# A change to a kernel

A Trainium2 kernel in Tile. Each change is traced through the code before it is run; then its result is given, and at the end why.

## The reference

~~~python
import numpy as np
import jax
import jax.numpy as jnp
def _softmax(x, axis=-1):
    return jax.nn.softmax(x, axis=axis)
def _gelu(x):
    return jax.nn.gelu(x, approximate=True)
def _silu(x):
    return jax.nn.silu(x)
def _sigmoid(x):
    return jax.nn.sigmoid(x)
def _layernorm(x, axis=-1, eps=1e-5):
    m = jnp.mean(x, axis=axis, keepdims=True)
    v = jnp.var(x, axis=axis, keepdims=True)
    return (x - m) / jnp.sqrt(v + eps)
def _scatter_add(tgt, idx, src, axis=0):
    return tgt.at[idx].add(src)
def _segment_sum(src, seg, n):
    return jax.ops.segment_sum(src, seg, n)
kernel_name = 'mk_adj_preln_d2_adj_256_2c36fb'
def setup_inputs(seed: int = 0):
    np.random.seed(seed)
    _w = jnp.asarray
    def _rec_inputs():
        import jax
        import jax.numpy as jnp
        _gk = jax.random.key(seed)
        x = -0.0005207 + 1.001 * jax.random.normal(jax.random.fold_in(_gk, 1), (16, 1024, 256), jnp.float32)
        _a = jax.random.bernoulli(jax.random.fold_in(_gk, 2), 0.015625, (16, 1024, 1024))
        _a = jnp.logical_or(_a, jnp.swapaxes(_a, -1, -2))
        _a = jnp.logical_or(_a, jnp.eye(1024, dtype=bool))
        adj = _a.astype(jnp.int32)
        return x, adj
    x, adj = _rec_inputs()
    def _L0_gnn_setup():
        import jax, jax.numpy as jnp
        import numpy as np
        B, N, D, H = (4, 2048, 256, 8)
        HD = D // H
        DFF = 4 * D
        EPS = 1e-05
        def layer_norm(x, gamma, beta):
            mu = jnp.mean(x, axis=-1, keepdims=True)
            var = jnp.mean(jnp.square(x - mu), axis=-1, keepdims=True)
            return (x - mu) * jax.lax.rsqrt(var + EPS) * gamma + beta
        key = jax.random.key(seed)
        ks = jax.random.split(key, 10)
        x = jax.random.normal(ks[0], (B, N, D), dtype=jnp.float32)
        adj = jax.random.randint(ks[1], (B, N, N), 0, 2).astype(jnp.int32)
        idx = jnp.arange(N)
        adj = adj.at[:, idx, idx].set(1)
        gamma1 = 1.0 + 0.02 * jax.random.normal(ks[2], (D,), dtype=jnp.float32)
        beta1 = 0.02 * jax.random.normal(ks[3], (D,), dtype=jnp.float32)
        gamma2 = 1.0 + 0.02 * jax.random.normal(ks[4], (D,), dtype=jnp.float32)
        beta2 = 0.02 * jax.random.normal(ks[5], (D,), dtype=jnp.float32)
        W1 = 0.02 * jax.random.normal(ks[6], (D, DFF), dtype=jnp.float32)
        b1 = 0.01 * jax.random.normal(ks[7], (DFF,), dtype=jnp.float32)
        W2 = 0.02 * jax.random.normal(ks[8], (DFF, D), dtype=jnp.float32)
        b2 = 0.01 * jax.random.normal(ks[9], (D,), dtype=jnp.float32)
        return {'x': x, 'adj_matrix': adj, 'gamma1': gamma1, 'beta1': beta1, 'gamma2': gamma2, 'beta2': beta2, 'W1': W1, 'b1': b1, 'W2': W2, 'b2': b2}
    _L0_gnn_all = _L0_gnn_setup()
    _L0_gnn_in = {k: v for k, v in _L0_gnn_all.items() if k in ('gamma1', 'beta1', 'gamma2', 'beta2', 'W1', 'b1', 'W2', 'b2', )}
    del _L0_gnn_all
    def _L1_gnn_setup():
        import jax, jax.numpy as jnp
        import numpy as np
        B, N, F_IN, F_OUT = (1, 8192, 256, 256)
        ALPHA = 0.2
        NEG_INF = -9000000000000000.0
        key = jax.random.key(seed)
        ks = jax.random.split(key, 8)
        feat = jax.random.normal(ks[0], (B, N, F_IN), dtype=jnp.float32)
        adj = jax.random.randint(ks[1], (B, N, N), 0, 2, dtype=jnp.int32)
        s = 1.414 * (6.0 / (F_IN + F_OUT)) ** 0.5
        W = jax.random.uniform(ks[2], (F_IN, F_OUT), minval=-s, maxval=s, dtype=jnp.float32)
        a_1 = jax.random.normal(ks[3], (F_OUT, 1), dtype=jnp.float32) * 0.1
        a_2 = jax.random.normal(ks[4], (F_OUT, 1), dtype=jnp.float32) * 0.1
        a_12 = jax.random.normal(ks[5], (F_OUT, F_OUT), dtype=jnp.float32) * (1.0 / F_OUT ** 0.5)
        W_1 = jax.random.uniform(ks[6], (F_IN, F_OUT), minval=-s, maxval=s, dtype=jnp.float32)
        W_2 = jax.random.uniform(ks[7], (F_IN, F_OUT), minval=-s, maxval=s, dtype=jnp.float32)
        return {'feat': feat, 'adj': adj, 'W': W, 'a_1': a_1, 'a_2': a_2, 'a_12': a_12, 'W_1': W_1, 'W_2': W_2}
    _L1_gnn_all = _L1_gnn_setup()
    _L1_gnn_in = {k: v for k, v in _L1_gnn_all.items() if k in ('W', 'a_1', 'a_2', 'a_12', 'W_1', 'W_2', )}
    del _L1_gnn_all
    return {
        "x": x,
        "adj": adj,
        "L0_gnn_gamma1": _L0_gnn_in["gamma1"],
        "L0_gnn_beta1": _L0_gnn_in["beta1"],
        "L0_gnn_gamma2": _L0_gnn_in["gamma2"],
        "L0_gnn_beta2": _L0_gnn_in["beta2"],
        "L0_gnn_W1": _L0_gnn_in["W1"],
        "L0_gnn_b1": _L0_gnn_in["b1"],
        "L0_gnn_W2": _L0_gnn_in["W2"],
        "L0_gnn_b2": _L0_gnn_in["b2"],
        "L1_gnn_W": _L1_gnn_in["W"],
        "L1_gnn_a_1": _L1_gnn_in["a_1"],
        "L1_gnn_a_2": _L1_gnn_in["a_2"],
        "L1_gnn_a_12": _L1_gnn_in["a_12"],
        "L1_gnn_W_1": _L1_gnn_in["W_1"],
        "L1_gnn_W_2": _L1_gnn_in["W_2"],
    }
def reference(x, adj, L0_gnn_gamma1, L0_gnn_beta1, L0_gnn_gamma2, L0_gnn_beta2, L0_gnn_W1, L0_gnn_b1, L0_gnn_W2, L0_gnn_b2, L1_gnn_W, L1_gnn_a_1, L1_gnn_a_2, L1_gnn_a_12, L1_gnn_W_1, L1_gnn_W_2):
    import jax
    import jax.numpy as jnp
    def _L0_gnn_ref(x, adj_matrix, gamma1, beta1, gamma2, beta2, W1, b1, W2, b2):
        import jax, jax.numpy as jnp
        import numpy as np
        B, N, D, H = (4, 2048, 256, 8)
        HD = D // H
        DFF = 4 * D
        EPS = 1e-05
        def layer_norm(x, gamma, beta):
            mu = jnp.mean(x, axis=-1, keepdims=True)
            var = jnp.mean(jnp.square(x - mu), axis=-1, keepdims=True)
            return (x - mu) * jax.lax.rsqrt(var + EPS) * gamma + beta
        b_, n_, d_ = x.shape
        normed = layer_norm(x, gamma1, beta1)
        qkv = normed.reshape(b_, n_, H, HD).transpose(0, 2, 1, 3)
        scale = 1.0 / jnp.sqrt(jnp.asarray(HD, dtype=x.dtype))
        scores = jnp.einsum('bhqd,bhkd->bhqk', qkv, qkv) * scale
        mask = adj_matrix[:, None, :, :] > 0
        masked = jnp.where(mask, scores, -jnp.inf)
        attn = jax.nn.softmax(masked, axis=-1)
        out = jnp.einsum('bhqk,bhkd->bhqd', attn, qkv)
        out = out.transpose(0, 2, 1, 3).reshape(b_, n_, d_)
        x = x + out
        y = layer_norm(x, gamma2, beta2)
        mlp = jax.nn.gelu(y @ W1 + b1, approximate=False) @ W2 + b2
        return x + mlp
    def _L1_gnn_ref(feat, adj, W, a_1, a_2, a_12, W_1, W_2):
        import jax, jax.numpy as jnp
        import numpy as np
        B, N, F_IN, F_OUT = (1, 8192, 256, 256)
        ALPHA = 0.2
        NEG_INF = -9000000000000000.0
        h = jnp.matmul(feat, W)
        Ax = jnp.matmul(h, a_1)
        Ay = jnp.matmul(h, a_2)
        A_xy = jnp.matmul(jnp.matmul(h, a_12), jnp.swapaxes(h, 1, 2))
        logits = jnp.swapaxes(Ax, 1, 2) + Ay + A_xy
        e = jax.nn.leaky_relu(logits, negative_slope=ALPHA)
        e = jnp.where(adj > 0, e, NEG_INF)
        attention = jax.nn.softmax(e, axis=-1)
        h_prime = jnp.matmul(attention, feat)
        h_out = jnp.matmul(feat, W_1) + jnp.matmul(h_prime, W_2)
        return jax.nn.elu(h_out)
    h = jnp.maximum(_layernorm(x, axis=-1), 0.0)
    x = x + _L0_gnn_ref(h, adj, L0_gnn_gamma1, L0_gnn_beta1, L0_gnn_gamma2, L0_gnn_beta2, L0_gnn_W1, L0_gnn_b1, L0_gnn_W2, L0_gnn_b2)
    h = jnp.maximum(_layernorm(x, axis=-1), 0.0)
    x = x + _L1_gnn_ref(h, adj, L1_gnn_W, L1_gnn_a_1, L1_gnn_a_2, L1_gnn_a_12, L1_gnn_W_1, L1_gnn_W_2)
    return x
~~~

## The kernel

This version passes the check below. Parts that the changes do not touch are left out, as marked.

~~~python
import math
from contextlib import ExitStack
import concourse.bass as bass
import concourse.tile as tile
from concourse import mybir
from concourse.masks import make_identity
from concourse._compat import with_exitstack
F32 = mybir.dt.float32
BF16 = mybir.dt.bfloat16
I32 = mybir.dt.int32
AF = mybir.ActivationFunctionType
ALU = mybir.AluOpType
P = 128
EPS = 1e-5
NEG = -(2.0**53)
ALPHA = 0.2
@with_exitstack
def general_path(
    ctx: ExitStack,
    tc: tile.TileContext,
    x: bass.AP,
    adj: bass.AP,
# ... lines 23 to 37 left out
):
    nc = tc.nc
    B, N, D = x.shape
    DFF = W1.shape[1]
    H, HD = 8, D // 8
    SLOT = 64
    NT = N // P
    NPAIR = H // 2
    DC = D // P
    FC = DFF // P
    QW = 512
    NQH = N // QW
    TPH = QW // P
    SCALE = 1.0 / math.sqrt(HD)
    const = ctx.enter_context(tc.tile_pool(name="const", bufs=1))
    xp = ctx.enter_context(tc.tile_pool(name="xp", bufs=2))
    adjp = ctx.enter_context(tc.tile_pool(name="adjp", bufs=2))
    mqp = ctx.enter_context(tc.tile_pool(name="mqp", bufs=NT + 2))
    mkp = ctx.enter_context(tc.tile_pool(name="mkp", bufs=NT))
    bigp = ctx.enter_context(tc.tile_pool(name="bigp", bufs=3))
    midp = ctx.enter_context(tc.tile_pool(name="midp", bufs=5))
    rowp = ctx.enter_context(tc.tile_pool(name="rowp", bufs=5))
    tmpp = ctx.enter_context(tc.tile_pool(name="tmpp", bufs=2))
    smallp = ctx.enter_context(tc.tile_pool(name="smallp", bufs=3))
    psc = ctx.enter_context(tc.tile_pool(name="psc", bufs=3, space=bass.MemoryType.PSUM))
    psm = ctx.enter_context(tc.tile_pool(name="psm", bufs=2, space=bass.MemoryType.PSUM))
    def sc_tile(name):
        return psc.tile([P, 2, QW], F32, tag="sc", name=name)
    def ps_tile(shape, name, dtype=F32):
        return psm.tile(shape, dtype, tag="ps", name=name)
    def load_x():
        xt = xp.tile([P, NT, D], F32, tag="x", name=f"x_{b}")
        nc.sync.dma_start(xt, x[bass.ds(bi, 1)].rearrange("o (t p) d -> p (o t) d", p=P))
        return xt
    def load_mask(t):
        a = adjp.tile([P, N], I32, tag="adj", name=f"adj_{b}_{t}")
        nc.sync.dma_start(a, adj[bass.ds(bi, 1), t * P : (t + 1) * P, :].rearrange("o p k -> p (o k)"))
        m = mqp.tile([P, N], BF16, tag="mq", name=f"mq_{b}_{t}")
        nc.vector.tensor_scalar(m, a, 0.0, NEG, op0=ALU.is_le, op1=ALU.mult)
        return m
    ident = const.tile([P, P], F32, name="ident")
    make_identity(nc, ident)
    identb = const.tile([P, P], BF16, name="identb")
    nc.vector.tensor_copy(identb, ident)
    mhalf = const.tile([P, NT], F32, name="mhalf")
    nc.gpsimd.memset(mhalf, -0.5)
    def broadcast_row(src, name):
        t = const.tile([P, D], F32, name=name)
        nc.scalar.dma_start(t, bass.AP(tensor=src.tensor, offset=src.offset, ap=[[0, P], [1, D]]))
        return t
    def columns(src, n, name):
        t = const.tile([P, n], F32, name=name)
        nc.scalar.dma_start(t, bass.AP(tensor=src.tensor, offset=src.offset, ap=[[1, P], [P, n]]))
        return t
    def weight(src, name):
        k, n = src.shape
        t = const.tile([P, k // P, n], F32, name=name)
        nc.scalar.dma_start(t, src.rearrange("(c p) n -> p c n", p=P))
        return t
# ... lines 97 to 105 left out
    w2 = weight(W2, "w2")
# ... lines 107 to 110 left out
    def norm_stats(src, nt, name):
        st = smallp.tile([P, nt, nc.vector.BN_STATS_DIM], F32, tag="st", name=f"st_{name}")
        mv = smallp.tile([P, nt, nc.vector.BN_AGGR_DIM], F32, tag="mv", name=f"mv_{name}")
        for t in range(nt):
            nc.vector.bn_stats(st[:, t, :], src[:, t, :])
            nc.vector.bn_aggr(mv[:, t, :], st[:, t, :])
        ve = smallp.tile([P, nt], F32, tag="ve", name=f"ve_{name}")
        nc.vector.tensor_scalar_add(ve, mv[:, :, 1], EPS)
        rs = smallp.tile([P, nt], F32, tag="rs", name=f"rs_{name}")
        nc.gpsimd.tensor_tensor(rs, ve, mhalf[:, :nt], op=ALU.pow)
        return mv, rs
    def normalize(dst, src, mv, rs, t):
        nc.vector.tensor_scalar(
            dst, src, mv[:, t, 0:1], rs[:, t : t + 1], op0=ALU.subtract, op1=ALU.mult
        )
    b = 0
    with tc.For_i(0, B, 1) as bi:
# ... lines 128 to 130 left out
        h = midp.tile([P, NT, D], F32, tag="mid", name=f"h_{b}")
# ... lines 132 to 134 left out
        va = bigp.tile([P, NT, H, SLOT], F32, tag="big", name=f"va_{b}")
# ... lines 136 to 138 left out
        kT = bigp.tile([P, NPAIR, N], F32, tag="big", name=f"kT_{b}")
        for t in range(NT):
            nrm = tmpp.tile([P, D], F32, tag="w1", bufs=4, name=f"nrm_{b}_{t}")
# ... lines 142 to 154 left out
        qT = bigp.tile([P, NPAIR, N], F32, tag="big", name=f"qT_{b}")
        for t in range(NT):
            mx = smallp.tile([P, H], F32, tag="mx", name=f"mx_{b}_{t}")
# ... lines 158 to 181 left out
            bad = smallp.tile([P, H], F32, tag="bad", name=f"bad_{b}_{t}")
            nc.vector.tensor_scalar(bad, mx, 1.0e23, 0.0, op0=ALU.mult, op1=ALU.mult)
            qa = tmpp.tile([P, H, SLOT], F32, tag="w2", name=f"qa_{b}_{t}")
# ... lines 185 to 193 left out
        for kt in range(NT):
# ... lines 195 to 197 left out
            m = mkp.tile([P, N], BF16, tag="mk", name=f"mk_{b}_{kt}")
            nc.scalar.copy(m, pt.rearrange("p t q -> p (t q)"))
            mk.append(m)
        def scores(pr, qh, kt):
            sc = sc_tile(f"s2_{b}_{pr}_{qh}_{kt}")
            qs = slice(qh * QW, (qh + 1) * QW)
            for j in range(2):
                nc.tensor.matmul(sc[:, j, :], identb, mk[kt][:, qs], start=True, stop=False)
            for j in range(2):
                r = j * SLOT
                nc.tensor.matmul(
                    sc[:, j, :],
                    kT[r : r + HD + 1, pr, kt * P : (kt + 1) * P],
                    qT[r : r + HD + 1, pr, qs],
                    start=False,
                    stop=True,
                )
            e = rowp.tile([P, 2, QW], F32, tag="row", name=f"e_{b}_{pr}_{qh}_{kt}")
            nc.scalar.activation(e, sc, AF.Exp, scale=SCALE)
            return e
        o_ps = {}
        def weigh(pr, qh, kt, e):
            if kt == 0:
                o_ps[pr, qh] = ps_tile([P, QW], f"o_{b}_{pr}_{qh}")
            o = o_ps[pr, qh]
            for j in range(2):
                nc.tensor.matmul(
                    o[j * SLOT : (j + 1) * SLOT, :],
                    va[:, kt, 2 * pr + j, :],
                    e[:, j, :],
                    start=(kt == 0),
                    stop=(kt == NT - 1),
                )
            if kt < NT - 1:
                return
            os = tmpp.tile([P, QW], F32, tag="w2", name=f"os_{b}_{pr}_{qh}")
            nc.vector.tensor_copy(os, o)
            pt = ps_tile([P, TPH, 2, SLOT], f"pto_{b}_{pr}_{qh}")
            for t in range(TPH):
                nc.tensor.transpose(
                    pt[:, t].rearrange("p j s -> p (j s)"), os[:, t * P : (t + 1) * P], ident
                )
            rl = smallp.tile([P, TPH, 2], F32, tag="rl", name=f"rl_{b}_{pr}_{qh}")
            nc.vector.reciprocal(rl, pt[:, :, :, HD])
            ot = tmpp.tile([P, TPH, 2, HD], F32, tag="w1", bufs=4, name=f"ot_{b}_{pr}_{qh}")
            nc.vector.tensor_mul(
                ot, pt[:, :, :, :HD], rl.unsqueeze(3).to_broadcast([P, TPH, 2, HD])
            )
            hs = h[:, qh * TPH : (qh + 1) * TPH, pr * 2 * HD : (pr + 1) * 2 * HD]
            nc.gpsimd.tensor_add(hs, hs, ot.rearrange("p t j d -> p t (j d)"))
        units = [(pr, qh, kt) for pr in range(NPAIR) for qh in range(NQH) for kt in range(NT)]
        before = None
# ... lines 250 to 256 left out
        for qh in range(NQH):
            y = rowp.tile([P, TPH, D], F32, tag="row", name=f"y_{b}_{qh}")
            yT = midp.tile([P, DC, QW], F32, tag="mid", name=f"yT_{b}_{qh}")
            for t in range(TPH):
                normalize(y[:, t, :], h[:, qh * TPH + t, :], mv, rs, qh * TPH + t)
            for dc in range(DC):
                pt = ps_tile([P, TPH, P], f"pty_{b}_{qh}_{dc}")
                for t in range(TPH):
                    nc.tensor.transpose(pt[:, t, :], y[:, t, dc * P : (dc + 1) * P], ident)
# ... lines 266 to 273 left out
            for t in range(qh * TPH, (qh + 1) * TPH):
                nc.gpsimd.tensor_add(h[:, t, :], h[:, t, :], b2r)
                nc.gpsimd.tensor_add(xt[:, t, :], xt[:, t, :], h[:, t, :])
            hid = bigp.tile([P, FC, QW], F32, tag="big", name=f"hid_{b}_{qh}")
            for f0 in range(0, FC, 2):
# ... lines 279 to 291 left out
            for t in range(TPH):
                po = ps_tile([P, D], f"po_{b}_{qh}_{t}")
                for f in range(FC):
                    nc.tensor.matmul(
                        po,
                        hid[:, f, t * P : (t + 1) * P],
                        w2[:, f, :],
                        start=(f == 0),
                        stop=(f == FC - 1),
# ... lines 301 to 304 left out
        fT = midp.tile([P, DC, N], F32, tag="mid", name=f"fT_{b}")
        for qh in range(NQH):
            ft = rowp.tile([P, TPH, D], F32, tag="row", name=f"ft_{b}_{qh}")
            for t in range(TPH):
                normalize(ft[:, t, :], xt[:, qh * TPH + t, :], mv, rs, qh * TPH + t)
            for dc in range(DC):
                pt = ps_tile([P, TPH, P], f"ptf_{b}_{qh}_{dc}")
                for t in range(TPH):
                    nc.tensor.transpose(pt[:, t, :], ft[:, t, dc * P : (dc + 1) * P], ident)
# ... lines 314 to 316 left out
        hT = midp.tile([P, DC, N], F32, tag="mid", name=f"hT_{b}")
        tT = midp.tile([P, DC, N], F32, tag="mid", name=f"tT_{b}")
        def project(dst, wt, src, name, bias=None):
            for oc in range(DC):
                pp = sc_tile(f"{name}_{b}_{oc}")
                for dc in range(DC):
                    for qh in range(NQH):
                        nc.tensor.matmul(
                            pp[:, qh, :],
                            wt[:, dc, oc * P : (oc + 1) * P],
                            src[:, dc, qh * QW : (qh + 1) * QW],
                            start=(dc == 0),
                            stop=(dc == DC - 1),
                        )
                pf = pp.rearrange("p c q -> p (c q)")
                if bias is None:
                    nc.scalar.copy(dst[:, oc, :], pf)
                else:
                    nc.vector.tensor_scalar_add(dst[:, oc, :], pf, bias[:, oc : oc + 1])
        project(hT, wl, fT, "phT")
        project(tT, wa, hT, "ptT", a1c)
        pay = ps_tile([P, NT], f"pay_{b}")
        for t in range(NT):
            for dc in range(DC):
# ... lines 341 to 347 left out
        ay = smallp.tile([P, NT], F32, tag="ay", name=f"ay_{b}")
        nc.vector.tensor_copy(ay, pay)
        gw = midp.tile([P, NT, D], F32, tag="mid", name=f"gw_{b}")
        for t0 in range(0, NT, 2):
            pg = ps_tile([P, 2, D], f"pg_{b}_{t0}")
            for t in range(t0, t0 + 2):
                for dc in range(DC):
# ... lines 355 to 362 left out
        def logits(t):
# ... lines 364 to 373 left out
            e = rowp.tile([P, N], F32, tag="row", name=f"e1_{b}_{t}")
# ... lines 375 to 377 left out
            m1 = smallp.tile([P, 3], F32, tag="m1", name=f"m1_{b}_{t}")
# ... lines 379 to 386 left out
            l1 = smallp.tile([P, 2], F32, tag="l1", name=f"l1_{b}_{t}")
            nc.scalar.activation(e, e, AF.Exp, bias=m1[:, 2:3], accum_out=l1[:, 0:1])
            nc.vector.reciprocal(l1[:, 1:2], l1[:, 0:1])
            return e, l1
        def attend(t, e, l1):
            pt = sc_tile(f"ptp_{b}_{t}").rearrange("p c (k q) -> p (c k) q", q=P)
            for kt in range(NT):
                nc.tensor.transpose(pt[:, kt, :], e[:, kt * P : (kt + 1) * P], ident)
            pT = rowp.tile([P, NT, P], F32, tag="row", name=f"pT_{b}_{t}")
            nc.scalar.copy(pT[:, : NT // 2], pt[:, : NT // 2])
            nc.vector.tensor_copy(pT[:, NT // 2 :], pt[:, NT // 2 :])
            pf = ps_tile([P, D], f"pf_{b}_{t}")
            for dc in range(DC):
                nc.tensor.matmul(
# ... lines 401 to 406 left out
            z = tmpp.tile([P, D], F32, tag="w1", bufs=4, name=f"z_{b}_{t}")
            nc.scalar.copy(z, pf)
            pa = ps_tile([P, D], f"pa_{b}_{t}")
            for kt in range(NT):
                nc.tensor.matmul(
# ... lines 412 to 414 left out
            en = tmpp.tile([P, D], F32, tag="w1", bufs=4, name=f"en_{b}_{t}")
# ... lines 416 to 418 left out
            nc.vector.scalar_tensor_tensor(z, z, 0.0, en, op0=ALU.max, op1=ALU.add)
            nc.gpsimd.tensor_add(z, z, xt[:, t, :])
            nc.sync.dma_start(out[bass.ds(bi, 1), t * P : (t + 1) * P, :].rearrange("o p d -> p (o d)"), z)
        before = None
        for t in range(NT):
# ... lines 424 to 449 left out
):
    nc = tc.nc
    B, N, D = x.shape
    DFF = W1.shape[1]
    H, HD = 8, D // 8
    GH = 4
    NG = H // GH
    NT = N // P
    DC = D // P
    FC = DFF // P
    QW = 512
    NQH = N // QW
    TPH = QW // P
    CW = 256
    NCH = N // CW
    TPC = CW // P
    SCALE = 1.0 / math.sqrt(HD)
    pool = lambda name, bufs, **kw: ctx.enter_context(tc.tile_pool(name=name, bufs=bufs, **kw))
    const = pool("const", 1)
    xap = pool("xap", 2)
    xbp = pool("xbp", NT + 2)
    adjp = pool("adjp", 2)
    mqp = pool("mqp", 2)
    mkp = pool("mkp", 2)
    hp = pool("hp", 2)
    vp = pool("vp", 2)
    midp = pool("midp", 3)
    ep = pool("ep", 4)
    lp1 = pool("lp1", 2)
    tmpp = pool("tmpp", 2)
    smallp = pool("smallp", 3)
    psc = pool("psc", 1, space=bass.MemoryType.PSUM)
    pso = pool("pso", 1, space=bass.MemoryType.PSUM)
    psm = pool("psm", 2, space=bass.MemoryType.PSUM)
    def ps_tile(shape, name, dtype=F32):
        return psm.tile(shape, dtype, tag="ps", name=name)
    def load_mask(b, t, tag, bufs):
        m = mqp.tile([P, N], BF16, tag=tag, bufs=bufs, name=f"{tag}_{b}_{t}")
        for c in range(0, N, QW):
            a = adjp.tile([P, QW], I32, tag="adj", name=f"adj_{tag}_{b}_{t}_{c}")
            nc.sync.dma_start(a, adj[b, t * P : (t + 1) * P, c : c + QW])
            nc.vector.tensor_scalar(m[:, c : c + QW], a, 0.0, NEG, op0=ALU.is_le, op1=ALU.mult)
        return m
    ident = const.tile([P, P], F32, name="ident")
    make_identity(nc, ident)
    identb = const.tile([P, P], BF16, name="identb")
    nc.vector.tensor_copy(identb, ident)
    ones = const.tile([P, HD], F32, name="ones")
    nc.gpsimd.memset(ones, 1.0)
    mhalf = const.tile([P, NT], F32, name="mhalf")
    nc.gpsimd.memset(mhalf, -0.5)
    def broadcast_row(src, name):
        t = const.tile([P, D], F32, name=name)
        nc.scalar.dma_start(t, bass.AP(tensor=src.tensor, offset=src.offset, ap=[[0, P], [1, D]]))
        return t
    def columns(src, n, name):
        t = const.tile([P, n], F32, name=name)
        nc.scalar.dma_start(t, bass.AP(tensor=src.tensor, offset=src.offset, ap=[[1, P], [P, n]]))
        return t
    def weight(src, name, pad=0):
        k, n = src.shape
        t = const.tile([P, k // P, n + pad], F32, name=name)
        nc.scalar.dma_start(t[:, :, :n], src.rearrange("(c p) n -> p c n", p=P))
        return t
    g1 = broadcast_row(gamma1, "g1")
    be1 = broadcast_row(beta1, "be1")
# ... lines 516 to 521 left out
    w1 = weight(W1, "w1")
    w2 = weight(W2, "w2")
    wo1 = weight(W_1, "wo1")
    wo2 = weight(W_2, "wo2", pad=2)
    wm = const.tile([P, DC, D], F32, name="wm")
    w_a1 = const.tile([P, DC], F32, name="w_a1")
    def staged(src, name):
        t = ep.tile([P, DC, D], F32, tag="e", name=name)
        nc.scalar.dma_start(t, src.rearrange("(c p) n -> p c n", p=P))
        return t
    def transposed(src, name):
        dst = ep.tile([P, DC, D], F32, tag="e", name=name)
        for oc in range(DC):
            pt = ps_tile([P, DC, P], f"p_{name}_{oc}")
            for ic in range(DC):
                nc.tensor.transpose(pt[:, ic, :], src[:, ic, oc * P : (oc + 1) * P], ident)
            nc.vector.tensor_copy(dst[:, oc, :], pt.rearrange("p c q -> p (c q)"))
        return dst
    def product(dst, lhs, rhs, n, name):
        for oc in range(DC):
            pp = ps_tile([P, n], f"p_{name}_{oc}")
            for kc in range(DC):
                nc.tensor.matmul(
                    pp,
                    lhs[:, kc, oc * P : (oc + 1) * P],
                    rhs[:, kc, :n],
                    start=(kc == 0),
                    stop=(kc == DC - 1),
                )
            nc.vector.tensor_copy(dst[:, oc, :], pp)
    wT = transposed(staged(W, "wl"), "wT")
    waT = transposed(staged(a_12, "wa"), "waT")
    wb = ep.tile([P, DC, D], F32, tag="e", name="wb")
# ... lines 555 to 557 left out
    product(wo2[:, :, D : D + 1], wT, a2c.unsqueeze(2), 1, "w_a2")
    nc.gpsimd.memset(wo2[:, :, D + 1 : D + 2], 0.0)
    def norm_stats(srcs, name):
        nt = len(srcs)
        st = smallp.tile([P, nt, nc.vector.BN_STATS_DIM], F32, tag="st", name=f"st_{name}")
        mv = smallp.tile([P, nt, nc.vector.BN_AGGR_DIM], F32, tag="mv", name=f"mv_{name}")
        for t in range(nt):
            nc.vector.bn_stats(st[:, t, :], srcs[t])
            nc.vector.bn_aggr(mv[:, t, :], st[:, t, :])
        ve = smallp.tile([P, nt], F32, tag="ve", name=f"ve_{name}")
        nc.vector.tensor_scalar_add(ve, mv[:, :, 1], EPS)
        rs = smallp.tile([P, nt], F32, tag="rs", name=f"rs_{name}")
        nc.gpsimd.tensor_tensor(rs, ve, mhalf[:, :nt], op=ALU.pow)
        return mv, rs
    def normalize(dst, src, mv, rs, t):
        nc.vector.tensor_scalar(
            dst, src, mv[:, t, 0:1], rs[:, t : t + 1], op0=ALU.subtract, op1=ALU.mult
        )
    hs = {}
    def prologue(b, st):
        h = hs[b] = hp.tile([P, NT, D], F32, tag="h", name=f"h_{b}")
        for t0 in range(0, NT, TPC):
            xa = xap.tile([P, TPC, D], F32, tag="xa", name=f"xa_{b}_{t0}")
# ... lines 581 to 589 left out
        va = st["va"] = vp.tile([P, NT, D], F32, tag="va", name=f"va_{b}")
        kT = st["kT"] = vp.tile([P, NG, N], F32, tag="kT", name=f"kT_{b}")
        for t0 in range(0, NT, TPC):
            mv, rs = norm_stats([h[:, t0 + i, :] for i in range(TPC)], f"b{b}_{t0}")
            for i in range(TPC):
                t = t0 + i
                nrm = tmpp.tile([P, D], F32, tag="w1", bufs=4, name=f"nrm_{b}_{t}")
                normalize(nrm, h[:, t, :], mv, rs, i)
                nc.gpsimd.tensor_mul(nrm, nrm, g1)
                nc.gpsimd.tensor_add(va[:, t, :], nrm, be1)
            yield
            for i in range(TPC):
                t = t0 + i
                pt = ps_tile([P, NG, P], f"ptk_{b}_{t}")
                for g in range(NG):
                    nc.tensor.transpose(pt[:, g, :], va[:, t, g * P : (g + 1) * P], ident)
                nc.scalar.copy(kT[:, :, t * P : (t + 1) * P], pt)
            yield
    def turn_masks(b, qh, st):
        m = st[qh] = mkp.tile([P, NT, QW], BF16, tag="mk", name=f"mk_{b}_{qh}")
        ahead = load_mask(b, qh * TPH, "mqa", 2)
        for t in range(TPH):
            mq, ahead = ahead, None
            if t + 1 < TPH:
                ahead = load_mask(b, qh * TPH + t + 1, "mqa", 2)
            yield
            pt = ps_tile([P, NT, P], f"ptm_{b}_{qh}_{t}", BF16)
            for kt in range(NT):
                nc.tensor.transpose(pt[:, kt, :], mq[:, kt * P : (kt + 1) * P], identb)
            nc.scalar.copy(m[:, :, t * P : (t + 1) * P], pt)
    scored, summed = [], []
    def finish(b, qh, g, cs):
        h = hs[b]
        pts = []
        for n, c in cs:
            pt = ps_tile([P, TPH, P], f"pt{n}_{b}_{g}_{qh}")
            for t in range(TPH):
                nc.tensor.transpose(pt[:, t, :], c[:, t * P : (t + 1) * P], ident)
            pts.append(pt.rearrange("p t (j d) -> p t j d", d=HD))
        rl = smallp.tile([P, TPH, GH], F32, tag="rl", name=f"rl_{b}_{g}_{qh}")
        nc.vector.reciprocal(rl, pts[0][:, :, :, 0])
        ot = tmpp.tile([P, TPH, GH, HD], F32, tag="w2", bufs=3, name=f"ot_{b}_{g}_{qh}")
        nc.vector.tensor_mul(ot, pts[1], rl.unsqueeze(3).to_broadcast([P, TPH, GH, HD]))
        ho = h[:, qh * TPH : (qh + 1) * TPH, g * P : (g + 1) * P]
        nc.gpsimd.tensor_add(ho, ho, ot.rearrange("p t j d -> p t (j d)"))
    def attention(b, st):
        va, kT = st["va"], st["kT"]
        def scores(qh, g, kt):
            qs = slice(qh * QW, (qh + 1) * QW)
            sc = psc.tile([P, GH, QW], F32, tag="sc", name=f"s_{b}_{g}_{qh}_{kt}")
            for j in range(GH):
                r = slice(j * HD, (j + 1) * HD)
                nc.tensor.matmul(
                    sc[:, j, :],
                    kT[r, g, kt * P : (kt + 1) * P],
                    kT[r, g, qs],
                    start=True,
                    stop=True,
                )
            mb = st[qh][:, kt, :].unsqueeze(1).to_broadcast([P, 2, QW])
            es = []
            for i in range(2):
                e = ep.tile([P, 2, QW], F32, tag="e", name=f"e_{b}_{g}_{qh}_{kt}_{i}")
                nc.vector.tensor_tensor(e, sc[:, 2 * i : 2 * i + 2, :], mb, op=ALU.add)
                nc.scalar.activation(e, e, AF.Exp, scale=SCALE)
                es.append(e)
            return es
        acc = {}
        def weigh(qh, g, kt, es):
            if kt == 0:
                acc[g, qh] = [
                    pso.tile([P, QW], F32, tag=n, name=f"{n}_{b}_{g}_{qh}") for n in ("o", "den")
                ]
            o, den = acc[g, qh]
            for dst, lhs in (
                (o, [va[:, kt, (g * GH + j) * HD : (g * GH + j + 1) * HD] for j in range(GH)]),
                (den, [ones] * GH),
            ):
                for j in range(GH):
                    nc.tensor.matmul(
                        dst[j * HD : (j + 1) * HD, :],
                        lhs[j],
                        es[j // 2][:, j % 2, :],
                        start=(kt == 0),
                        stop=(kt == NT - 1),
                    )
            if kt < NT - 1:
                return
            cs = []
            for src, n in ((den, "ds"), (o, "os")):
                c = tmpp.tile([P, QW], F32, tag="w2", bufs=3, name=f"{n}_{b}_{g}_{qh}")
                (nc.vector.tensor_copy if n == "os" else nc.scalar.copy)(c, src)
                cs.append((n, c))
            summed.append((b, qh, g, cs))
        units = [(qh, g, kt) for qh in range(NQH) for g in range(NG) for kt in range(NT)]
        for u in units:
            es = scores(*u)
            while summed:
                finish(*summed.pop())
            while scored:
                f, args = scored.pop()
                f(*args)
            scored.append((weigh, (*u, es)))
            yield
    def close_attention():
        while scored:
            f, args = scored.pop()
            f(*args)
        yield
        while summed:
            finish(*summed.pop())
    def rest(b, tail):
        h = hs[b]
        xt = []
        for t in range(NT):
            xt.append(xbp.tile([P, D], F32, tag="xb", name=f"xb_{b}_{t}"))
            nc.sync.dma_start(xt[t], x[b, t * P : (t + 1) * P, :])
        def prepare(c):
            ts = range(c * TPC, (c + 1) * TPC)
            mv, rs = norm_stats([h[:, t, :] for t in ts], f"c{b}_{c}")
            y = tmpp.tile([P, TPC, D], F32, tag="y", name=f"y_{b}_{c}")
            for i, t in enumerate(ts):
                normalize(y[:, i, :], h[:, t, :], mv, rs, i)
                nc.gpsimd.tensor_add(h[:, t, :], h[:, t, :], b2r)
                nc.gpsimd.tensor_add(xt[t], xt[t], h[:, t, :])
            return y
        def turn(c, y):
            yT = tmpp.tile([P, DC, CW], F32, tag="yT", name=f"yT_{b}_{c}")
            pt = ps_tile([P, DC, CW], f"pty_{b}_{c}")
            for dc in range(DC):
                for i in range(TPC):
                    nc.tensor.transpose(
                        pt[:, dc, i * P : (i + 1) * P], y[:, i, dc * P : (dc + 1) * P], ident
                    )
            for dc in range(DC):
                nc.vector.tensor_scalar(
                    yT[:, dc, :],
                    pt[:, dc, :],
                    g2[:, dc : dc + 1],
                    be2[:, dc : dc + 1],
                    op0=ALU.mult,
                    op1=ALU.add,
                )
            return yT
        def expand(c, yT):
            hid = midp.tile([P, FC, CW], F32, tag="mid", name=f"hid_{b}_{c}")
            for f0 in range(0, FC, 2):
                ph = ps_tile([P, 2, CW], f"ph_{b}_{c}_{f0}")
                for i in range(2):
                    for dc in range(DC):
                        nc.tensor.matmul(
                            ph[:, i, :],
                            w1[:, dc, (f0 + i) * P : (f0 + i + 1) * P],
                            yT[:, dc, :],
                            start=(dc == 0),
                            stop=(dc == DC - 1),
                        )
                nc.vector.tensor_tensor(
                    hid[:, f0 : f0 + 2, :],
                    ph,
                    b1c[:, f0 : f0 + 2].unsqueeze(2).to_broadcast([P, 2, CW]),
                    op=ALU.add,
                )
                yield 1.75, True
            nc.scalar.activation(hid, hid, AF.Gelu)
            return hid
        def contract(c, hid):
            for i in range(TPC):
                t = c * TPC + i
                po = ps_tile([P, D], f"po_{b}_{t}")
                for f in range(FC):
                    nc.tensor.matmul(
                        po,
                        hid[:, f, i * P : (i + 1) * P],
                        w2[:, f, :],
                        start=(f == 0),
                        stop=(f == FC - 1),
                    )
                nc.vector.tensor_add(xt[t], po, xt[t])
                yield 3.5, True
        def prepare1(c):
            mv, rs = norm_stats(xt[c * TPC : (c + 1) * TPC], f"d{b}_{c}")
            ft = tmpp.tile([P, TPC, D], F32, tag="y", name=f"ft_{b}_{c}")
            for i in range(TPC):
                normalize(ft[:, i, :], xt[c * TPC + i], mv, rs, i)
            return ft
        def turn1(c, ft, fT):
            pt = ps_tile([P, DC, CW], f"ptf_{b}_{c}")
            for i in range(TPC):
                for dc in range(DC):
                    nc.tensor.transpose(
                        pt[:, dc, i * P : (i + 1) * P], ft[:, i, dc * P : (dc + 1) * P], ident
                    )
            nc.scalar.activation(fT[:, :, c * CW : (c + 1) * CW], pt, AF.Relu)
        def project(qh, fT, tT):
            for oc in range(DC):
                pp = ps_tile([P, QW], f"ptT_{b}_{oc}_{qh}")
                for dc in range(DC):
                    nc.tensor.matmul(
# ... lines 789 to 799 left out
                )
                yield 1.75, True
        def values(t, fT, gw):
            pg = ps_tile([P, D + 2], f"pg_{b}_{t}")
            for dc in range(DC):
                nc.tensor.matmul(
                    pg,
                    fT[:, dc, t * P : (t + 1) * P],
                    wo2[:, dc, :],
                    start=(dc == 0),
                    stop=(dc == DC - 1),
                )
            nc.scalar.copy(gw[:, t, :], pg)
            return 0.9, t % 2 == 1
        def logits(t, c, e):
            lg = ps_tile([P, QW], f"lg_{b}_{t}_{c}")
            for dc in range(DC):
                nc.tensor.matmul(
# ... lines 818 to 826 left out
        def soften(t, e, mq):
            m1 = smallp.tile([P, 3], F32, tag="m1", name=f"m1_{b}_{t}")
# ... lines 829 to 836 left out
            l1 = smallp.tile([P, 2], F32, tag="l1", name=f"l1_{b}_{t}")
            nc.scalar.activation(e, e, AF.Exp, bias=m1[:, 2:3], accum_out=l1[:, 0:1])
            nc.vector.reciprocal(l1[:, 1:2], l1[:, 0:1])
            return l1
        def turn_weights(t, e, half):
            pt = ps_tile([P, TPH, P], f"ptp_{b}_{t}_{half}")
            for i in range(TPH):
                k = half * TPH + i
                nc.tensor.transpose(pt[:, i, :], e[:, k * P : (k + 1) * P], ident)
            pT = lp1.tile([P, TPH, P], F32, tag="pT", bufs=3, name=f"pT_{b}_{t}_{half}")
            nc.scalar.copy(pT, pt)
            return pT
        def attend(t, pTs, l1):
            z = tmpp.tile([P, D], F32, tag="w1", bufs=4, name=f"z_{b}_{t}")
            pf = ps_tile([P, D], f"pf_{b}_{t}")
            for dc in range(DC):
                nc.tensor.matmul(
# ... lines 854 to 858 left out
                )
            nc.scalar.copy(z, pf)
            pa = ps_tile([P, D], f"pa_{b}_{t}")
            for kt in range(NT):
                nc.tensor.matmul(
# ... lines 864 to 870 left out
            en = tmpp.tile([P, D], F32, tag="w1", bufs=4, name=f"en_{b}_{t}")
            nc.vector.tensor_scalar_min(en, z, 0.0)
            nc.scalar.activation(en, en, AF.Exp)
            nc.vector.tensor_scalar_add(en, en, -1.0)
            nc.vector.scalar_tensor_tensor(z, z, 0.0, en, op0=ALU.max, op1=ALU.add)
            nc.gpsimd.tensor_add(z, z, xt[t])
            nc.sync.dma_start(out[b, t * P : (t + 1) * P, :], z)
        y = {0: prepare(0), 1: prepare(1)}
        yield 0.0, True
        yT = {0: turn(0, y[0])}
        yield 0.5, True
        hid = {0: (yield from expand(0, yT[0]))}
        y[2] = prepare(2)
        yT[1] = turn(1, y[1])
        yield 0.5, True
        yield from tail()
        hid[1] = yield from expand(1, yT[1])
        y[3] = prepare(3)
        yT[2] = turn(2, y[2])
        yield 0.5, True
        yield from contract(0, hid[0])
        hid[2] = yield from expand(2, yT[2])
        yT[3] = turn(3, y[3])
        yield 0.5, True
        yield from contract(1, hid[1])
        ft = {0: prepare1(0)}
        hid[3] = yield from expand(3, yT[3])
        ft[1] = prepare1(1)
        yield from contract(2, hid[2])
        fT = midp.tile([P, DC, N], F32, tag="mid", name=f"fT_{b}")
        turn1(0, ft[0], fT)
        yield 0.5, False
        turn1(1, ft[1], fT)
        yield 0.5, True
        ft[2] = prepare1(2)
        yield from contract(3, hid[3])
        tT = midp.tile([P, DC, N], F32, tag="mid", name=f"tT_{b}")
        gw = midp.tile([P, NT, D + 2], F32, tag="gw", bufs=1, name=f"gw_{b}")
        ft[3] = prepare1(3)
        yield from project(0, fT, tT)
        turn1(2, ft[2], fT)
        yield 0.5, True
        for t in range(NT // 2):
            yield values(t, fT, gw)
        turn1(3, ft[3], fT)
        yield 0.5, True
        for t in range(NT // 2, NT - 2):
            yield values(t, fT, gw)
        yield from project(1, fT, tT)
        for t in range(NT - 2, NT):
            yield values(t, fT, gw)
        mq = load_mask(b, 0, "mqb", 3)
        before = None
        for t in range(NT):
            ahead = load_mask(b, t + 1, "mqb", 3) if t + 1 < NT else None
            e = lp1.tile([P, N], F32, tag="e1", name=f"e1_{b}_{t}")
            for c in range(NQH):
# ... lines 928 to 930 left out
            if before is not None:
                pTs = [turn_weights(before[0], before[1], i) for i in range(2)]
                yield 0.9, True
                attend(before[0], pTs, before[2])
                yield 4.4, True
            else:
                yield 0.0, True
            before = (t, e, l1)
            mq = ahead
        def tail():
            pTs = [turn_weights(before[0], before[1], i) for i in range(2)]
            yield 0.9, True
            attend(before[0], pTs, before[2])
            yield 4.4, True
        return tail
    B_US = 151.0
    def spread(pieces, n, start, end):
        yield start
        for i, _ in enumerate(pieces):
            yield start + (end - start) * (i + 1) / n
    states = [{} for _ in range(B + 1)]
    def stream_a():
        for b in range(B):
            yield from spread(attention(b, states[b]), 32, b, b + 1)
        yield from spread(close_attention(), 2, B, B + 0.05)
    def stream_b():
        tail = lambda: iter(())
        for b in range(B):
            done = 0.0
            place = b + 0.95
            yield place
            pieces = rest(b, tail)
            while True:
                try:
                    us, others = next(pieces)
                except StopIteration as end:
                    tail = end.value
                    break
                done += us
                if others:
                    place = b + 1 + done / B_US
                yield place
        for _ in tail():
            yield B + 1
    def stream_c():
        for b in range(B):
            yield from spread(prologue(b, states[b]), 12, b - 0.6, b - 0.05)
    def stream_m():
        for b in range(B):
            for qh in range(NQH):
                yield from spread(turn_masks(b, qh, states[b]), 4, b + 0.5 * qh - 0.4, b + 0.5 * qh - 0.03)
    streams = [stream_a(), stream_b(), stream_c(), stream_m()]
    places = [next(s, None) for s in streams]
    while any(p is not None for p in places):
        i = min((p, i) for i, p in enumerate(places) if p is not None)[1]
        places[i] = next(streams[i], None)
    last = None
    for i in nc.cur_bb.bb.instructions:
        if i.engine == mybir.EngineType.PE:
            if last is not None:
                tc.add_manual_dep(
# ... lines 992 to 999 left out
BOUND = 72.0
def kernel_body(tc, x, adj, gamma1, beta1, *rest):
    nc = tc.nc
    D = x.shape[2]
    with tc.tile_pool(name="bound", bufs=1) as pool:
        r = pool.tile([1, 2, D], F32, name="bound_rows")
        for i, src in enumerate((gamma1, beta1)):
            nc.sync.dma_start(
                r[:, i, :], bass.AP(tensor=src.tensor, offset=src.offset, ap=[[0, 1], [1, D]])
            )
        m = pool.tile([1, 2], F32, name="bound_max")
        nc.vector.tensor_reduce(
            m, r, axis=mybir.AxisListType.X, op=ALU.max, apply_absolute_value=True
        )
        s = pool.tile([1, 1], F32, name="bound_sum")
        nc.vector.tensor_scalar_mul(s, m[:, 1:2], math.sqrt(32.0))
        nc.vector.scalar_tensor_tensor(s, m[:, 0:1], 16.0, s, op0=ALU.mult, op1=ALU.add)
        flag = pool.tile([1, 1], I32, name="bounded")
# ... lines 1018 to 1025 left out
_INS = [
# ... lines 1027 to 1030 left out
def kernel(**inputs):
    import numpy as _np
    import concourse.bacc as _bacc
    import concourse.tile as _tile
    from concourse import mybir as _mybir
    from concourse.bass_utils import run_bass_kernel_spmd as _run
    nc = _bacc.Bacc("TRN2", target_bir_lowering=False, num_devices=1)
    arrays, args = {}, []
    for name in _INS:
        a = _np.ascontiguousarray(inputs[name])
        arrays[f"in_{name}_dram"] = a
        args.append(nc.dram_tensor(f"in_{name}_dram", a.shape, _mybir.dt.from_np(a.dtype), kind="ExternalInput").ap())
    shape = inputs["x"].shape
    args.append(nc.dram_tensor("out_0_dram", shape, _mybir.dt.float32, kind="ExternalOutput").ap())
    with _tile.TileContext(nc) as tc:
        kernel_body(tc, *args)
    r = _run(nc, [arrays], core_ids=[0])
    return r.results[0]["out_0_dram"]
~~~

## The check

Each version is built for the chip and then run in the instruction-level simulator with its race detector on. The run must end, and the outputs must be finite and agree with the reference within bounds. A version can fail by a data race, a semaphore race, a deadlock, NaN or inf, wrong values, a read of memory that it has not written, or a refusal by the build. The simulator fills memory that was never written with NaN and refuses most reads of bytes that still belong to an earlier tile. Tile gives a tile its slot at its first write; tiles of one tag take their slots in the order in which the code first writes them, while other ready work may be reordered; a deadlock over slots is found when the kernel is built.

## Change 1, to the kernel above

~~~diff
--- before.py
+++ after.py
@@ -475,12 +475,13 @@
     vp = pool("vp", 2)
     midp = pool("midp", 3)
     ep = pool("ep", 4)
+    accp = pool("accp", 1)
     lp1 = pool("lp1", 2)
     tmpp = pool("tmpp", 2)
     smallp = pool("smallp", 3)
     psc = pool("psc", 1, space=bass.MemoryType.PSUM)
     pso = pool("pso", 1, space=bass.MemoryType.PSUM)
-    psm = pool("psm", 2, space=bass.MemoryType.PSUM)
+    psm = pool("psm", 3, space=bass.MemoryType.PSUM)
     def ps_tile(shape, name, dtype=F32):
         return psm.tile(shape, dtype, tag="ps", name=name)
     def load_mask(b, t, tag, bufs):
@@ -617,11 +618,20 @@
             for kt in range(NT):
                 nc.tensor.transpose(pt[:, kt, :], mq[:, kt * P : (kt + 1) * P], identb)
             nc.scalar.copy(m[:, :, t * P : (t + 1) * P], pt)
-    scored, summed = [], []
-    def finish(b, qh, g, cs):
+    scored, weighed, totalled = [], [], []
+    def total(b, qh, g, os, acc):
+        den = ps_tile([P, QW], f"den_{b}_{g}_{qh}")
+        for j in range(GH):
+            nc.tensor.matmul(
+                den[j * HD : (j + 1) * HD, :], ones, acc[j // 2][:, j % 2, :], start=True, stop=True
+            )
+        ds = tmpp.tile([P, QW], F32, tag="w2", bufs=3, name=f"ds_{b}_{g}_{qh}")
+        nc.scalar.copy(ds, den)
+        totalled.append((b, qh, g, ds, os))
+    def finish(b, qh, g, ds, os):
         h = hs[b]
         pts = []
-        for n, c in cs:
+        for n, c in (("ds", ds), ("os", os)):
             pt = ps_tile([P, TPH, P], f"pt{n}_{b}_{g}_{qh}")
             for t in range(TPH):
                 nc.tensor.transpose(pt[:, t, :], c[:, t * P : (t + 1) * P], ident)
@@ -657,47 +667,51 @@
         acc = {}
         def weigh(qh, g, kt, es):
             if kt == 0:
-                acc[g, qh] = [
-                    pso.tile([P, QW], F32, tag=n, name=f"{n}_{b}_{g}_{qh}") for n in ("o", "den")
+                acc[g, qh] = pso.tile([P, QW], F32, tag="o", name=f"o_{b}_{g}_{qh}")
+            o = acc[g, qh]
+            for j in range(GH):
+                nc.tensor.matmul(
+                    o[j * HD : (j + 1) * HD, :],
+                    va[:, kt, (g * GH + j) * HD : (g * GH + j + 1) * HD],
+                    es[j // 2][:, j % 2, :],
+                    start=(kt == 0),
+                    stop=(kt == NT - 1),
+                )
+            if kt == NT - 1:
+                c = tmpp.tile([P, QW], F32, tag="w2", bufs=3, name=f"os_{b}_{g}_{qh}")
+                nc.vector.tensor_copy(c, o)
+                weighed.append((b, qh, g, c, sums.pop((g, qh))))
+        sums, first = {}, {}
+        def add_up(qh, g, kt, es):
+            if kt == 0:
+                first[g, qh] = es
+                return
+            if kt == 1:
+                sums[g, qh] = [
+                    accp.tile([P, 2, QW], F32, tag=f"acc{i}", name=f"acc_{b}_{g}_{qh}_{i}")
+                    for i in range(2)
                 ]
-            o, den = acc[g, qh]
-            for dst, lhs in (
-                (o, [va[:, kt, (g * GH + j) * HD : (g * GH + j + 1) * HD] for j in range(GH)]),
-                (den, [ones] * GH),
-            ):
-                for j in range(GH):
-                    nc.tensor.matmul(
-                        dst[j * HD : (j + 1) * HD, :],
-                        lhs[j],
-                        es[j // 2][:, j % 2, :],
-                        start=(kt == 0),
-                        stop=(kt == NT - 1),
-                    )
-            if kt < NT - 1:
-                return
-            cs = []
-            for src, n in ((den, "ds"), (o, "os")):
-                c = tmpp.tile([P, QW], F32, tag="w2", bufs=3, name=f"{n}_{b}_{g}_{qh}")
-                (nc.vector.tensor_copy if n == "os" else nc.scalar.copy)(c, src)
-                cs.append((n, c))
-            summed.append((b, qh, g, cs))
+            for i, a in enumerate(sums[g, qh]):
+                nc.gpsimd.tensor_add(a, first[g, qh][i] if kt == 1 else a, es[i])
         units = [(qh, g, kt) for qh in range(NQH) for g in range(NG) for kt in range(NT)]
         for u in units:
             es = scores(*u)
-            while summed:
-                finish(*summed.pop())
-            while scored:
-                f, args = scored.pop()
-                f(*args)
+            go_on()
             scored.append((weigh, (*u, es)))
+            add_up(*u, es)
             yield
-    def close_attention():
-        while scored:
+    def go_on():
+        if totalled:
+            finish(*totalled.pop())
+        if weighed:
+            total(*weighed.pop())
+        if scored:
             f, args = scored.pop()
             f(*args)
-        yield
-        while summed:
-            finish(*summed.pop())
+    def close_attention():
+        for _ in range(3):
+            go_on()
+            yield
     def rest(b, tail):
         h = hs[b]
         xt = []
@@ -880,10 +894,10 @@
         yT = {0: turn(0, y[0])}
         yield 0.5, True
         hid = {0: (yield from expand(0, yT[0]))}
-        y[2] = prepare(2)
         yT[1] = turn(1, y[1])
         yield 0.5, True
         yield from tail()
+        y[2] = prepare(2)
         hid[1] = yield from expand(1, yT[1])
         y[3] = prepare(3)
         yT[2] = turn(2, y[2])
@@ -952,7 +966,7 @@
     def stream_a():
         for b in range(B):
             yield from spread(attention(b, states[b]), 32, b, b + 1)
-        yield from spread(close_attention(), 2, B, B + 0.05)
+        yield from spread(close_attention(), 3, B, B + 0.05)
     def stream_b():
         tail = lambda: iter(())
         for b in range(B):
~~~

### Trace

1. The hunks, in order.
- Pools: new SBUF pool `accp` (bufs 1); `psm` goes from 2 to 3 PSUM slots.
- `total`/`finish`: `den` moves to a "ps" tile with four single matmuls over `acc`; `ds` stays on tag "w2" (3 slots); `finish` takes `ds, os`.
- `weigh`/`add_up`/`go_on`: `pso` keeps only "o"; GpSimd sums the "e" tiles (4 slots) into "acc0"/"acc1"; `finish`, `total`, `weigh` run one each per unit; `close_attention` takes three steps.
- `rest`: `y[2] = prepare(2)` moves behind `turn(1)` and `tail()`; tags "y", "xb", tile `h`.
- `stream_a`: spread count 2 becomes 3.

2. PSUM: "sc" is [P,4,512] fp32 = 4 banks, "o" 1 bank, "ps" 3 slots of one bank (largest 2048 B). 4+1+3 = 8 banks, equal to the 8 available.

3. SBUF, bytes per partition, tiles padded to 32 B, each tag holding its own slots. const: ident 512, identb 256, ones 128, mhalf 32, g1 and be1 2048, b2r 1024, w1 8192, w2 8192, wo1 2048, wo2 2080, wm 2048, w_a1 32, five small column tiles about 160: 26752 (lines 516 to 521 are left out, so the last item is approximate). xap 2×2048 = 4096. xbp 10×1024 = 10240. adjp 4096. mqp: mqa 2×2048 + mqb 3×2048 = 10240. mkp 2×8192 = 16384. hp 16384. vp: va 16384 + kT 16384 = 32768. midp: mid 3×8192 + gw 8×258×4 = 8256: 32832. ep 4×4096 = 16384. lp1: e1 8192 + pT 6144 = 14336. tmpp: w1 4096, w2 6144, y 4096, yT 4096 = 18432. smallp: about 8 tags × 3 × 32 to 64 B, near 900. Running sum: 26752, 30848, 41088, 45184, 55424, 71808, 88192, 120960, 153792, 170176, 184512, 202944, 203850. New accp: 2×4096 = 8192, total 212042. The Trainium skill, "SBUF — State Buffer", gives about 208 KiB usable, 212992 B. The open "bound" pool adds 2048 + 96 B, giving about 214190, some 1200 B above 212992, if its space stays reserved while the path runs. Whether the paths are called inside that `with` is in lines left out. The figure is approximate, so space is a real risk that the printed lines do not settle.

4. Does "e" run out of slots? Each unit writes two e tiles; four slots hold two units. Unit k's scores need the slots of unit k-2, whose readers are `weigh(k-2)` (issued in unit k-1's `go_on`) and `add_up`. For kt=0 the adding read happens at kt=1: `tensor_add(a, first[g, qh][i] if kt == 1 else a, es[i])`, issued in unit 1, before unit 2's scores. All readers precede the reuse. The dict keeping `first` adds no access, since it is read at kt==1 only.

5. Does "acc" (one slot per tag) block? Group G: u7 adds the last tile. Next group u0': `go_on` runs `weigh(G,7)` and appends to `weighed`; `add_up` at kt=0 only stores `es`. u1': `go_on` runs `total(G)`, which reads acc, and then `add_up` at kt=1 first writes the new acc. The reader is issued before the new first write, so the slot frees. `sums.pop((g, qh))` across batches uses the closure of the queued `weigh`, which holds its own `sums`. The first write covers the whole tile, and es[0]+es[1]+…+es[7] is complete before `total`.

6. "w2", three slots. u0': `os` (slot 1). u1': `ds` (slot 2). u2': `finish` transposes both, then `ot` (slot 3). The next `os` comes at u0'' long after. Three live at most. "o": `weigh(G',0)` at u1' writes after the copy of G's `o` at u0'. In `finish` two "ps" tiles are live at once, against three slots.

7. Values and legality. `ones` is [128,32]; `den[j*32:(j+1)*32] = ones.T @ acc[j//2][:, j%2]` sums over the 128 key partitions of a sum over kt, which is the full denominator of head j. Each `start=True` clears bits only in its own quadrant of the bank, as the Trainium skill, "PSUM — Partial Sum Buffer", states, and nothing accumulates after it. The four writes are column tiles, with K=128, so there is one row tile. The GpSimd adds use SBUF operands only, and each core touches its own partitions.

8. The delay. `finish` of the last group (qh=1, g=1) of batch b formerly ran in u1 of batch b+1; it now runs in u2. It writes `h[:, 4:8, 128:256]`. Who reads those rows? `prepare(2)` covers tiles 4,5 and `prepare(3)` tiles 6,7. Tile follows issue order, so `finish` must be traced before `prepare(2)`, or the values are wrong.
Stream a places: resumed at place b+1 (the last yield of batch b) it yields `start` = b+1; resumed at b+1 it runs u0 and yields b+1+1/32; u1 runs at b+1.03125; u2 runs at b+1.0625.
Stream b: place b+0.95 runs `prepare(0), prepare(1)`, yields b+1.0. Ties go to index 0, so u0 runs first. Then `turn(0)`, done 0.5. `expand(0)` yields four times: 2.25, 4.0, 5.75, 7.5. Then `turn(1)`, yield 0.5: done 8.0, place b+1+8/151 = b+1.0530. The old `prepare(2)` ran at 7.5/151 = 0.0497, after u1 at 0.031, matching the passing code.

9. Batch b≥1: `tail()` yields 0.9 then 4.4: done 13.3, place +0.088, above 0.0625. `finish` in u2 precedes `prepare(2)`; the order holds.

10. Batch 0: `tail = lambda: iter(())` is empty. Stream b resumes at place 1.0530 and passes straight to `y[2] = prepare(2)`. Stream a stands at 1.0625, larger, so u2 of batch 1 has not been traced. `prepare(2)` of batch 0 therefore takes `norm_stats` and `normalize` of `h[:, 4:6, :]`, and adds `h` into `xt[4]`, `xt[5]`, before `finish(0, 1, 1)` adds the attention output to columns 128:256. Check of go_on order: u0 of batch 1 finds `totalled` and `weighed` empty, runs `weigh(7)`; u1 runs `total`; u2 runs `finish`. The count stands. Tile orders the later write behind the reads, so there is no race, and `h` was written in `prologue`, so the bytes are finite. Rows 512 to 767 of batch 0 lack four heads of attention output in both the residual and the second layer norm, and the error spreads through layer 1 to neighbours. `prepare(3)` follows `expand(1)`, whose first yield moves to 9.75/151 = 0.0646, past u2, so tiles 6,7 are right.

11. Last batch b=15: `close_attention` steps run at 16, 16.0167, 16.033, all before `prepare(2)` at 16.088. Group (qh=0, g=1) finishes at u18, place b+0.56, before `prepare(0)` at b+0.95. "y" slots: y2 follows `turn(0)`, which frees y0.

12. Weighing. The missed update of `h` in batch 0 is certain on every schedule when this path runs; the bound is about 16×1.06 + 5.7×0.06 ≈ 17, which points to this path against `BOUND = 72.0`, though the comparison is left out. The SBUF total lies within about 1 KiB of an approximate limit and would be met first if it overflowed, but that depends on unprinted lines. The forecast is finite but wrong values in batch 0, with a refusal for space second.

Verdict before the run: it gives wrong values (chance of passing: 5 in 100).

### Result

The version gave wrong values.

~~~text
output 0 (16, 1024, 256): relative error 4.453e-02 (under 2e-2 is asked for); farthest at (0, 636, 213): 5.820425987243652 for 12.557461738586426
~~~

## Trying a fix

Step 10 found this. In the message's (0, 636, 213), batch 0 is where `tail()` is empty, row 636 is in tile 4 and column 213 in group g=1. A repair that keeps the delayed `finish` must trace `prepare(2)` after unit 2; moving it behind `expand(1)` holds in every batch.

~~~diff
--- before.py
+++ after.py
@@ -898,6 +898,6 @@
         yield 0.5, True
         yield from tail()
+        hid[1] = yield from expand(1, yT[1])
         y[2] = prepare(2)
-        hid[1] = yield from expand(1, yT[1])
         y[3] = prepare(3)
         yT[2] = turn(2, y[2])
~~~

In batch 0 `expand(1)` yields four times, ending at 15/151 = 0.099, past unit 2 at 0.0625, so `finish` is traced before `prepare(2)`. Both "y" slots are free once `turn(0)` and `turn(1)` have read theirs, and `turn(2)` still follows. No pool grows, and the failing version already built and ran. A smaller error hidden behind this one is the remaining risk, and a slight one. Chance of passing: 93 in 100.

The patched version passed the check.

The pass confirms that `prepare(2)` was traced too early and that the rest of the change fits and computes rightly; the patched version was not run on a chip. The patch cures the order in the program itself. It gives up tracing `prepare(2)` ahead of `expand(1)`, in later batches too, where `tail()` already gave enough delay. The order still rests on hand-set places. The empty starting `tail` is another place to mend.

## Why change 1 failed

Two rules decide: Tile takes dependencies from the order in which instructions are traced, and the kernel's stream loop always advances the stream with the smallest place.

The empty `tail` also stands in the original kernel. There `finish` at 1.03125 preceded `prepare(2)` at 1 + 7.5/151 = 1.0497. With change 1 a chip would also execute the read before the update and give the same wrong rows (not run).

The trace in hindsight. No step was contradicted by the runs. Step 10 decided it, using the places from step 8.

Step 3 rested on left-out constant tiles and on whether the "bound" pool stays reserved. Step 12 rested on guessed values for the bound and on a left-out comparison. Step 10 took the writing of `h` in `prologue` from left-out lines.

The results settle the first two doubts. The build found room, and the patched version keeps `accp`, so space was no second fault. The changed path is the one that ran.

To carry over. When a change delays a producer by a pipeline step in a kernel whose generator streams are interleaved by place, recompute the trace places of the producer and of each reader. Do the first batch separately, since an empty stand-in such as `iter(())` adds no delay there.
